# A change to a kernel

A Trainium2 kernel in Tile. Each change is traced through the code before it is run; then its result is given, and at the end why.

## The kernel

This version passes the check below. Parts that the changes do not touch are left out, as marked.

~~~python
from contextlib import ExitStack
import concourse.bass as bass
import concourse.tile as tile
from concourse import bass_isa, mybir
from concourse.masks import make_identity
from concourse._compat import with_exitstack
F32 = mybir.dt.float32
F32R = mybir.dt.float32r
BF16 = mybir.dt.bfloat16
I32 = mybir.dt.int32
I8 = mybir.dt.int8
I16 = mybir.dt.int16
# ... lines 13 to 17 left out
P = 128
R = 128
TAIL = 64
TILES = 4
# ... lines 22 to 52 left out
):
    nc = tc.nc
    N, D = x_in.shape
    H, _, O = w2.shape
    NC = -(-N // R)
    NF = D // P
    O1 = O + 1
    last_rows = N - (NC - 1) * R
    assert last_rows <= TAIL and TAIL + last_rows <= R
    def rows(c):
        return min(R, N - c * R)
    def move(engine, dst, src):
        if dst.shape[0] == last_rows:
            cut = last_rows // 16 * 16
            engine.dma_start(dst[:cut], src[:cut])
            return engine.dma_start(dst[cut:], src[cut:])
        return engine.dma_start(dst, src)
    sizes = [4, 4, 4, 4, 3, 3]
    assert sum(sizes) == NC
# ... lines 72 to 76 left out
    EARLY = NC // 2
    WG = KMAX * R
    def width(cs):
        return min(N, (cs[-1] + 1) * R) - cs[0] * R
# ... lines 81 to 83 left out
    dram = ctx.enter_context(tc.tile_pool(name="dram", bufs=1, space=DRAM))
# ... lines 85 to 139 left out
    corners = [
        (slice(0, last_rows), slice(0, HALF)),
        (slice(TAIL, TAIL + last_rows), slice(HALF, D)),
# ... lines 143 to 159 left out
    def norm(xc, n, scalar=False):
# ... lines 161 to 165 left out
        nc.scalar.activation(rs[:n], mv[:n, 1:2], AF.Sqrt, bias=eps[:n], scale=1.0)
        nc.vector.reciprocal(rs[:n], rs[:n])
        hn = common.tile([P, D], F32, name="hn", tag="t", bufs=3)
        if scalar:
# ... lines 170 to 173 left out
            nc.scalar.activation(hn[:n], xc[:n], AF.Relu, bias=shift[:n], scale=rs[:n])
# ... lines 175 to 308 left out
    assert NC % 2 == 0
# ... lines 310 to 322 left out
    def matmuls(acc, parts, weight, k, m):
        q = 2 if m < NC - 1 else 1
        for i in range(q):
            nc.tensor.matmul(
                acc[:R],
                weight[:, k * R : (k + 1) * R],
# ... lines 329 to 332 left out
    def aggregate(weight_of, parts, before, after, lead=2, ahead=()):
        units = [(g, m) for g in range(len(spans)) for m in range(NC)]
        weight, loaded, acc = {}, {}, {}
        def make(i):
            g, m = units[i]
            weight[i] = weight_of(m, spans[g])
        def multiply(i):
            g, m = units[i]
# ... lines 341 to 344 left out
            for k, c in enumerate(cs):
                matmuls(acc[c], parts[m], weight[i], k, m)
            del weight[i]
# ... lines 348 to 358 left out
        staged(len(units), (0, make), (lead, multiply))
        for c in spans[-1]:
            after(c, acc.pop(c), loaded.pop(c))
    x1 = dram.tile([N, D], F32, name="x1")
    x2 = dram.tile([N, D], F32, name="x2")
    x3 = dram.tile([N, D], F32, name="x3")
    s3 = dram.tile([N, D], F32, name="s3")
    rT = dram.tile([H, NC * R], F32, name="rT")
    with ExitStack() as ring_ctx:
# ... lines 368 to 392 left out
        with tc.tile_pool(name="l0", bufs=2) as wk, ExitStack() as ctx_l0:
            units = [(g, m) for g in range(len(groups)) for m in range(NC)]
            tiles, acc, sums, xs = {}, {}, {}, {}
            pairs, by_rows = {}, {}
            def load0(i):
                g, m = units[i]
# ... lines 399 to 405 left out
                wide = min(gw + P - R, N - c0)
# ... lines 407 to 414 left out
            def fenced(stage):
                def fn(i):
                    with ExitStack() as behind:
# ... lines 418 to 420 left out
                        for ins in (*fences.values(), *early):
                            behind.enter_context(tc.issue_after(ins))
                        stage(i)
                return fn
            def count0(i):
                g, m = units[i]
# ... lines 427 to 473 left out
            def sign0(i):
                g, m = units[i]
                n, gw = rows(m), width(groups[g])
                ar, cum, two = tiles[i]
                nc.scalar.activation(
# ... lines 479 to 482 left out
                    scale=-1.0,
# ... lines 484 to 486 left out
            def multiply0(i):
                g, m = units[i]
# ... lines 489 to 533 left out
            def invert_late(i):
                g, m = units[i]
                if g < len(groups) - 1 and m == NC - 3:
                    invert0(g)
            def evict_late(i):
                g, m = units[i]
                if g < len(groups) - 1 and m == NC - 1:
                    evict0(i)
            def evict0(i):
                g = units[i][0]
                nrm = sums.pop(g)
                for k, c in enumerate(groups[g]):
# ... lines 546 to 556 left out
                    else:
                        ins = nc.scalar.activation(r[:n], po[:n], AF.Relu, scale=nrm[:n, k])
                        fences["act"] = ins.ins
                    eng = nc.gpsimd if g < len(groups) - 1 else nc.vector
                    eng.tensor_tensor(xc[:n], xc[:n], r[:n], ALU.add)
                    sums1[c] = xc
            def save0(i):
                g, m = units[i]
# ... lines 565 to 580 left out
            fusion = Fusion(ctx_l0.enter_context(tc.tile_pool(name="fusion", bufs=1)))
            pieces_at = {}
            def at(i, fn, *args):
                pieces_at.setdefault(i, []).append((fn, args))
            for i in range(2):
                first_unit = (1 + 2 * i) * NC
                at(first_unit - 10, fusion.load, i)
                steps = [(fusion.turn, i, f) for f in range(NF) if i]
                steps += [(fusion.multiply, i, f, k) for f in range(NF) for k in range(NF)]
                for g, own in enumerate((steps[: len(steps) // 2], steps[len(steps) // 2 :])):
                    for n, step in enumerate(own):
                        at(first_unit + g * NC + 2 + n * (NC - 5) // len(own), *step)
                for k in range(NF):
                    at(first_unit + (4 if i else -4) + k, fusion.add, i, k)
            at(5 * NC + 2, fusion.close)
            def fuse0(i):
                for fn, args in pieces_at.pop(i, ()):
                    with ExitStack() as behind:
                        if "dve" in fences:
                            behind.enter_context(tc.issue_after(fences["dve"]))
                        fn(*args)
            first = [first_dense(lag, fn) for lag, fn in dense(x_in, product0, rows_of=paired)]
            staged(
                len(units),
# ... lines 605 to 615 left out
            assert not pieces_at
# ... lines 617 to 621 left out
        wk = ring_ctx.enter_context(tc.tile_pool(name="l1", bufs=1, side="right"))
# ... lines 623 to 648 left out
        nc.vector.tensor_scalar(last, last, float(N), 0.5, op0=ALU.add, op1=ALU.mult)
# ... lines 650 to 666 left out
        def turn(c):
            g, k = where[c]
            own = slice(k * R, k * R + P)
# ... lines 670 to 672 left out
                )
            ends = wk.tile([P, P], I16, name="ends", bufs=4)
            with tc.issue_after(loads[min(c + 4, NC - 1)]):
                nc.sync.dma_start(ends, packed[g][NC * R // 2 - P :, own], transpose=True)
            turned[c] = ends
        def finish(c):
            g, k = where[c]
            ends = turned.pop(c)
            nc.vector.tensor_copy(
                vT[g][:, k, (NC - 2) * R : NC * R].rearrange("p (e r) -> p e r", e=2),
                ends[:, P - R :].bitcast(mybir.dt.uint8).rearrange("p (r e) -> p e r", e=2),
            )
            nc.vector.memset(vT[g][:, k, N:], 1)
            if c == NC - 1:
                move(nc.sync, vT[g][TAIL : TAIL + last_rows, k, :], vT[g][:last_rows, k, :])
        def product1(c, xc, hT, size):
            n = rows(c)
            pn = ps.tile([P, D], F32, name="nb_ps", tag="ps")
            any_product(c, pn, hT, wn, size)
            h1[c] = halves(ring, pn, c)
            po = ps.tile([P, D], F32, name="line_ps", tag="ps")
            any_product(c, po, hT, wl, size)
            y = common.tile([P, D], F32, name="y", tag="t", bufs=3)
            for own in corners if c == NC - 1 else [(slice(0, n), slice(0, D))]:
                nc.vector.tensor_tensor(y[own], po[own], bl[own], ALU.add)
                nc.vector.scalar_tensor_tensor(
                    y[own], y[own], SLOPE1, y[own], op0=ALU.mult, op1=ALU.max
                )
                nc.gpsimd.tensor_tensor(xc[own], xc[own], y[own], ALU.add)
                move(nc.scalar, x1[c * R : c * R + n, own[1]], xc[own])
        def save_last(c):
            if c < len(groups[-1]):
                save1(groups[-1][c])
        staged(NC, *stages1, done=len(AHEAD))
        w2s = weights.tile([P, NF, H, O], F32, name="w2s", tag="w")
        for f in range(NF):
            nc.sync.dma_start(w2s[:, f], w2[:, f * P : (f + 1) * P, :].rearrange("h p o -> p h o"))
        def weight1(m, cs):
            kt = wk.tile([R, WG], F32R, name="kt", bufs=5)
            nc.vector.scalar_tensor_tensor(
                by_chunk(kt, cs),
                lastr[:, cs[0] * R : (cs[-1] + 1) * R].rearrange("p (c r) -> p c r", r=R),
                index[:R, m : m + 1],
                pattern(m, cs),
                op0=ALU.is_ge,
                op1=ALU.mult,
            )
            return kt
        def after1(c, acc, xc):
            n = rows(c)
            y = common.tile([P, D], F32, name="y", tag="t", bufs=3)
            nc.vector.scalar_tensor_tensor(
                y[:n], acc[:n], rcnt[:n, c : c + 1], bn[:n], op0=ALU.mult, op1=ALU.add
            )
            nc.vector.scalar_tensor_tensor(
                y[:n], y[:n], SLOPE1, y[:n], op0=ALU.mult, op1=ALU.max
            )
            eng = nc.vector if c in spans[-1] else nc.gpsimd
            eng.tensor_tensor(xc[:n], xc[:n], y[:n], ALU.add)
            sums1[c] = xc
            if c not in spans[-1]:
                save2(c)
        wmax = const.tile([P, 2], F32, name="wmax")
        def before1(c):
            if c == 2 * KMAX:
                for i, op in enumerate((ALU.max, ALU.min)):
                    nc.vector.tensor_reduce(
                        wmax[:, i : i + 1], w2s.rearrange("p f h o -> p (f h o)"), AX.X, op
                    )
            return load_x(x1, c)
        stages2 = dense(
            x2,
            lambda *args: product2(*args),
            False,
            [(3, lambda c: save_last2(c)), (4, lambda c: sums2(c)), (6, lambda c: rows2(c))],
            scalar=True,
        )
        ahead = [(m, emit_step, step, NC, stages2) for step, m in enumerate(AHEAD)]
        aggregate(weight1, h1, before1, after1, lead=4, ahead=ahead)
    BY_SIDE = [m for m in range(NC - 1) if m % 5 != 2]
# ... lines 753 to 759 stand in the diff
    assert all((hi - lo) % 4 == 0 for _, lo, hi in units)
    middle = [units[u][0] for u in range(2, len(units) - 2)]
    def in_tails(u, m):
        return m == NC - 1 and units[u][0] in middle
    steps = [
        (u, m)
        for u in range(len(units))
        for m in ((NC - 1, *range(NC - 1)) if 1 < u < len(units) - 1 else range(NC))
    ]
    def by_side(u, m):
        return 1 < u < len(units) - 1 and m in BY_SIDE
    whd = dram.tile([N, D], F32, name="whd")
    avT = dram.tile([D, N], F32, name="avT")
    sumT = dram.tile([NS, N], F32, name="sumT")
    late = ctx.enter_context(tc.tile_pool(name="late", bufs=1))
    f12 = late.tile([P, NC, 2 * H], F32, name="f12")
    nc.gpsimd.memset(f12, 0.0)
    er = late.tile([R, NC, H], F32, name="er")
    at_ctx = ctx.enter_context(ExitStack())
    at = at_ctx.enter_context(tc.tile_pool(name="att", bufs=1, reuse_waits="tile"))
    ef = at.tile([R, NC, H], F32, name="ef")
    ec = at.tile([R, NC, H], F32, name="ec")
    eb = at.tile([R, NC, H], F32, name="eb")
    parts = at.tile([R, NC * H * 8 + S], BF16, name="parts")
    nc.gpsimd.memset(parts, 0.0)
    parts_of = parts[:, : NC * H * 8].rearrange("p (m h k) -> p m h k", h=H, k=8)
    parts2 = at.tile([R, len(BY_SIDE), 2, H, 3], BF16, name="parts2")
    nc.gpsimd.memset(parts2, 0.0)
    one6 = at.tile([R, S], F32, name="one6")
    nc.gpsimd.memset(one6, 0.0)
    nc.gpsimd.memset(one6[:, 6:7], 1.0)
    row, weight, wh, whs, acc, sides, made, scaled = {}, {}, {}, {}, {}, {}, [], {}
    def load_row1(h, lo, hi):
        if lo == 0:
            row[h] = at.tile([R, N], F32, name="rb", bufs=2)
        src = rT[h : h + 1, lo:hi]
        nc.sync.dma_start(
            row[h][:, lo:hi],
            bass.AP(tensor=src.tensor, offset=src.offset, ap=[[0, R], [1, hi - lo]]),
        )
    LINES = len(middle) * last_rows
    assert LINES <= P
    def lines_of(h):
        i = middle.index(h)
        return slice(i * last_rows, (i + 1) * last_rows)
    def load_tails():
        g, k = where[NC - 1]
        for i, h in enumerate(middle):
            own = lines_of(h)
            src = rT[h : h + 1, :N]
            nc.sync.dma_start(
                tails_row[own],
                bass.AP(tensor=src.tensor, offset=src.offset, ap=[[0, last_rows], [1, N]]),
            )
            nc.sync.dma_start(tails_v[own], vT[g][:last_rows, k, :N])
            nc.sync.dma_start(tails_f[own, :1], f12[:last_rows, NC - 1, H + h : H + h + 1])
            nc.sync.dma_start(
                tails_w[own, i, :O], whd[(NC - 1) * R :, h * O : (h + 1) * O]
            )
            nc.sync.dma_start(tails_w[own, i, O:], one6[:last_rows])
    def exp_tails():
        f = tails_f[:LINES]
        nc.scalar.activation(f[:, 1:2], f[:, :1], AF.Exp)
        nc.scalar.activation(f[:, 2:3], f[:, :1], AF.Exp, scale=SLOPE2 - 1.0)
        nc.scalar.activation(tails_w[:LINES], tails_w[:LINES], AF.Copy, scale=f[:, 1:2])
    def make_tails():
        nc.vector.scalar_tensor_tensor(
            tails_row[:LINES],
            tails_row[:LINES],
            tails_f[:LINES, 2:3],
            tails_v[:LINES],
            op0=ALU.max,
            op1=ALU.mult,
        )
    GROUP = 3
    def load_wh(s):
        u = steps[s][0]
        h = units[u][0]
        t = at.tile([R, GROUP, O], F32, name="wh", bufs=3)
        ms = [m for v, m in steps[s : s + GROUP] if v == u and not in_tails(u, m)]
        full = [m for m in ms if m < NC - 1]
        k = len(full)
        for j, m in enumerate(sorted(ms)):
            wh[u, m] = t[:, j]
        if k:
            src = whd[full[0] * R : (full[0] + k) * R, h * O : (h + 1) * O]
            nc.sync.dma_start(t[:, :k], src.rearrange("(k p) o -> p k o", p=R))
        if k < len(ms):
            src = whd[(NC - 1) * R :, h * O : (h + 1) * O]
            nc.sync.dma_start(t[:last_rows, k], src)
    def scale(s):
        u, m = steps[s]
        h, q = units[u][0], rows(m)
        if in_tails(u, m):
            whs[s] = tails_w[:LINES, middle.index(h)]
            return
        t = at.tile([R, O + S], F32, name="whs", bufs=4)
        by = ef[:q, m, h : h + 1]
        ins = nc.scalar.activation(t[:q, :O], wh.pop((u, m))[:q], AF.Copy, scale=by)
        if not by_side(u, m):
            ins = nc.scalar.activation(t[:q, O:], one6[:q], AF.Copy, scale=by)
        scaled[s] = ins.ins
        whs[s] = t[:q]
    def make(s):
        u, m = steps[s]
        h, lo, hi = units[u]
        q = rows(m)
        g, k = where[m]
        if in_tails(u, m):
# ... lines 869 to 875 stand in the diff
            ec[:q, m, h : h + 1],
            vT[g][:q, k, lo:hi],
            op0=ALU.max,
            op1=ALU.mult,
        )
        weight[s] = t[:q]
        made.append(ins.ins)
    def compare(s):
        u, m = steps[s]
        h, lo, hi = units[u]
        q = rows(m)
        if by_side(u, m):
            b = at.tile([R, N], BF16, name="b", bufs=2)
            nc.scalar.activation(
                b[:q, : hi - lo],
                weight[s][:, : hi - lo],
                AF.Sigmoid,
                bias=eb[:q, m, h : h + 1],
                scale=STEEP,
            )
            sides[s] = b
    l2p = ctx.enter_context(ExitStack())
    pp = l2p.enter_context(tc.tile_pool(name="l2p", bufs=2, side="right", reuse_waits="tile"))
    arows = weights.tile([P, NF, D], F32, name="arows", tag="w")
    ar = [load_row(None, a, None, into=arows[:, i]) for i, a in enumerate((a1, a2))]
    products, firsts = {}, {}
    def product2(c, xc, hT, n):
        po = ps.tile([P, D], F32, name="wh_ps", tag="ps")
        any_product(c, po, hT, w2s.rearrange("p f h o -> p f (h o)"), n)
        wh = pp.tile([R, D], F32, name="wh", bufs=3)
        if c == NC - 1:
            for own in corners:
                nc.scalar.copy(wh[:n, own[1]], po[own])
        else:
            nc.scalar.copy(wh[:n], po[:n])
        move(nc.sync, whd[c * R : c * R + n, :], wh[:n])
        for i in range(2):
            t = products[c, i] = pp.tile([R, H, O], F32, name="wh_a", bufs=4)
            eng = nc.gpsimd if i else nc.vector
            ins = eng.tensor_tensor(
                t[:n].rearrange("p h o -> p (h o)"), wh[:n], ar[i][:n], ALU.mult
            )
            if i == 0:
                firsts[c] = ins.ins
            else:
                nc.gpsimd.tensor_tensor(
                    t[:n, :, : O // 2], t[:n, :, : O // 2], t[:n, :, O // 2 :], ALU.add
                )
    def sums2(c):
        n = rows(c)
        f = small.tile([P, 2, H], F32, name="f")
        with tc.issue_after(firsts[min(c + 1, NC - 1)]):
            for i in range(2):
                t = products.pop((c, i))
                nc.vector.tensor_reduce(f[:n, i, :], t[:n, :, : O // (1 + i)], AX.X, ALU.add)
        nc.vector.tensor_scalar(
            f12[:n, c, :],
            f[:n].rearrange("p i h -> p (i h)"),
            F_MAX + 1.0,
            -F_MAX - 1.0,
            op0=ALU.min,
            op1=ALU.max,
        )
# ... lines 939 to 947 stand in the diff
        nc.scalar.activation(ef[:, cs], f12[:R, cs, H:], AF.Exp)
        nc.scalar.activation(ec[:, cs], f12[:R, cs, H:], AF.Exp, scale=SLOPE2 - 1.0)
    def split(first, end):
        cs = slice(first, end)
        nc.scalar.mul(eb[:, cs], ec[:, cs], -STEEP * ABOVE)
        rest = common.tile([P, D], F32, name="rest", tag="t", bufs=3)
        rest = rest[:R, : (end - first) * H].rearrange("p (m h) -> p m h", h=H)
        for i in range(2):
            e = ef[:, cs]
            if i:
                nc.vector.tensor_tensor(rest, ec[:, cs], e, ALU.mult)
                e = rest
            for k in range(3):
                part = parts_of[:, cs, :, 3 * i + k]
                nc.scalar.copy(part, e)
                if k < 2:
                    nc.vector.tensor_tensor(rest, e, part, ALU.subtract)
                    e = rest
        for i, heads in enumerate((slice(1, H), slice(1, H - 1))):
            kinds = sorted({m % 5 for m in BY_SIDE})
            for r in kinds:
                ms = [m for m in BY_SIDE if m % 5 == r and first <= m < end]
                src = parts_of[:, ms[0] : ms[-1] + 1 : 5, heads, 3:6]
                at_i = [BY_SIDE.index(m) for m in ms]
                assert at_i == list(range(at_i[0], at_i[-1] + 1, len(kinds)))
# ... lines 973 to 979 stand in the diff
            if c == end - 1:
                exps_nodes(slice(first, end))
            for n in range(2):
                if first <= first + 2 * (c - end + 1) + n < end and c >= end - 1:
                    row2(first + 2 * (c - end + 1) + n)
        if c == EARLY - 1:
            exps2(slice(0, EARLY))
        if c == EARLY + 1:
            load_row1(*units[0])
            split(0, EARLY)
        if c == LATE:
# ... lines 991 to 997 stand in the diff
            save2(spans[-1][c])
    staged(NC, *stages2, done=len(AHEAD))
    l2p.close()
    tails_ctx = ctx.enter_context(ExitStack())
    tails = tails_ctx.enter_context(
        tc.tile_pool(name="tails", bufs=1, side="right", reuse_waits="tile")
    )
    tails_row = tails.tile([P, N], F32, name="tails_row")
    tails_v = tails.tile([P, N], mybir.dt.uint8, name="tails_v")
    tails_w = tails.tile([P, len(middle), O + S], F32, name="tails_w")
    nc.gpsimd.memset(tails_w, 0.0)
    tails_f = tails.tile([P, 3], F32, name="tails_f")
    kept3, l3_weights = {}, []
    def load3(c):
        n, cols = rows(c), slice(c * R, c * R + rows(c))
        aT = e3.tile([P, NF, R], F32, name="aT")
        sT = e3.tile([NS, R], F32, name="sT")
        at_cols = [0]
        if c == NC - 1:
            nc.gpsimd.memset(aT, 0.0)
            nc.gpsimd.memset(sT, 1.0)
            at_cols.append(TAIL)
        for j in at_cols:
            nc.sync.dma_start(
                aT[:, :, j : j + n], avT[:, cols].rearrange("(k p) n -> p k n", p=P)
            )
            nc.sync.dma_start(sT[:, j : j + n], sumT[:, cols])
        kept3[c] = load_x(x2, c, twice=True), aT, sT
    def turn3(c):
        xc, aT, sT = kept3[c]
        pr = ps.tile([P, 2, H], F32, name="sums_ps", tag="ps")
        nc.tensor.matmul(pr[:R], sT, mix[:NS], start=True, stop=True)
        pt = ps.tile([P, H, O], F32, name="av_ps", tag="ps")
        flat = pt.rearrange("p h o -> p (h o)")
        for k in range(NF):
            nc.tensor.transpose(flat[:R, k * P : (k + 1) * P], aT[:, k, :], ident)
        rs = e3.tile([R, H, 1], F32, name="rs")
        nc.vector.tensor_tensor(rs[:, :, 0], er[:, c], pr[:R, 0], ALU.mult)
        nc.vector.tensor_tensor(rs[:, :, 0], rs[:, :, 0], pr[:R, 1], ALU.add)
        nc.vector.tensor_scalar(rs[:, :, 0], rs[:, :, 0], TINY, None, op0=ALU.max)
        nc.vector.reciprocal(rs[:, :, 0], rs[:, :, 0])
        y = e3.tile([R, H, O], F32, name="y3")
        nc.vector.tensor_tensor(y, pt[:R], rs.to_broadcast([R, H, O]), ALU.mult)
        kept3[c] = xc, y.rearrange("p h o -> p (h o)")
    def elu3(c):
        xc, y = kept3[c]
        z = e3.tile([R, D], F32, name="z3")
        nc.gpsimd.tensor_scalar(z, y, 0.0, None, op0=ALU.min)
        nc.vector.scalar_tensor_tensor(xc[:R], y, 0.0, xc[:R], op0=ALU.max, op1=ALU.add)
        th = e3.tile([R, D], F32, name="th3", bufs=1)
        nc.scalar.activation(th, z, AF.Tanh, scale=0.5)
        nc.scalar.activation(z, z, AF.Exp)
        nc.vector.scalar_tensor_tensor(z, z, 1.0, th, op0=ALU.add, op1=ALU.mult)
        nc.vector.tensor_tensor(xc[:R], xc[:R], z, ALU.add)
        kept3[c] = xc
    def save3(c):
        n = rows(c)
        move(nc.scalar, x3[c * R : c * R + n, :], kept3[c][0][:n])
    def normalize3(c):
        kept3[c] = kept3[c], norm(kept3[c], R)
    def transpose3(c):
        kept3[c] = kept3[c][0], relu_T(kept3[c][1], R)
    def pieces(w):
        k = -(-w // 512)
        cuts = [round(i * w / k) for i in range(k + 1)]
        return list(zip(cuts, cuts[1:]))
    def sizes_of(u):
        _, lo, hi = units[u]
        return (hi - lo) // 2, (hi - lo) // 4
    def four(out, size, operands, s):
        for p, (a, b) in zip(out, pieces(size)):
            for j, (lhsT, rhs, part) in enumerate(operands):
                nc.tensor.matmul(
                    p[j * S : (j + 1) * S, : b - a],
                    lhsT,
                    rhs[:, part * size + a : part * size + b],
                    start=(s % NC == 0),
                    stop=(s % NC == NC - 1),
                )
    def multiply(s):
        u, m = steps[s]
        half, quarter = sizes_of(u)
        if s % NC == 0:
            acc[u] = [
                [ps.tile([P, 512], F32, name=name, tag="ps") for _ in pieces(w)]
                for name, w in (("av", half), ("sums", quarter))
            ]
        t, w = weight.pop(s), whs.pop(s)
        cols = [w[:, a : a + S] for a in range(0, O + S, S)]
        four(acc[u][0], half, [(cols[j % 2], t, j // 2) for j in range(4)], s)
        if not by_side(u, m):
            four(acc[u][1], quarter, [(cols[2], t, j) for j in range(4)], s)
    def multiply_sides(s):
        if s in sides:
            u, m = steps[s]
            h, q = units[u][0], rows(m)
            b = sides.pop(s)[:q]
            at_col = (m * H + h) * 8
            w = parts[:q, at_col : at_col + S]
            four(acc[u][1], sizes_of(u)[1], [(w, b, j) for j in range(4)], s)
    def evict(u, which):
        h, lo, hi = units[u]
        size = sizes_of(u)[which]
        dst, height, step = (sumT, 7, S) if which else (avT, O, O)
        for p, (a, b) in zip(acc[u][which], pieces(size)):
            tag, bufs = ("x", XBUFS) if (lo, hi) == (0, N) and which == 0 else ("t", 3)
            t = common.tile([P, D], F32, name="out", tag=tag, bufs=bufs)
            nc.scalar.copy(t[:, : b - a], p[:, : b - a])
            for j in range(P // step):
                nc.sync.dma_start(
                    dst[h * height : (h + 1) * height, lo + j * size + a : lo + j * size + b],
                    t[j * step : j * step + height, : b - a],
                )
    fourths = [0, cut // 2, cut, (cut + N) // 2, N]
    counted, masks = [], {}
    def pieces_of(j):
        return pieces(fourths[j + 1] - fourths[j])
    def mask(i, j):
        m = BY_SIDE[i]
        q = rows(m)
        g, k = where[m]
# ... lines 1119 to 1125 stand in the diff
        nc.scalar.copy(t[:q, :n], vT[g][:q, k, own])
    def count_neighbors(i):
        m = BY_SIDE[i]
        q = rows(m)
        if i == 0:
            counted.extend(
                ps.tile([P, 512], F32, name="adj_sums", tag="ps") for _ in pieces_of(0)
            )
        for n, p in enumerate(counted):
            for j in range(4):
                a, b = pieces_of(j)[n]
                nc.tensor.matmul(
                    p[j * S : j * S + 3 * H, : b - a],
                    parts2[:q, i, j // 2].rearrange("p h k -> p (h k)"),
                    masks[i, j][:q, a:b],
                    start=(i == 0),
                    stop=(i == len(BY_SIDE) - 1),
                )
        if i < len(BY_SIDE) - 1:
            return
        for n, p in enumerate(counted):
            t = common.tile([P, D], F32, name="out", tag="t", bufs=3)
            for j in range(4):
                a, b = pieces_of(j)[n]
                own = slice(j * S, j * S + 3 * H)
                nc.scalar.copy(t[own, : b - a], p[own, : b - a])
                nc.sync.dma_start(
                    sumT[7 * H :, fourths[j] + a : fourths[j] + b], t[own, : b - a]
                )
    def spread_nodes():
        nc.sync.dma_start(er[TAIL : TAIL + last_rows, NC - 1], er[:last_rows, NC - 1])
    def load_l3_weights():
        for i, name in enumerate(("wfs", "wfn")):
            l3_weights.append(load_weight(weights, fused[i], name, tag="w"))
# ... lines 1160 to 1172 stand in the diff
    behind(30, spread_nodes)
    for u in range(2, len(units)):
        if units[u][1] == 0:
            behind(max(1, u - 1) * NC + 2, load_row1, units[u][0], 0, N)
    for u in range(len(units)):
        behind((u + 1) * NC - 1, evict, u, 0)
        behind(min((u + 1) * NC, len(steps) - 1), evict, u, 1)
    for i in range(len(BY_SIDE)):
        first = 1 + 39 * i // 16
        for j in range(4):
            behind(first + j // 2, mask, i, j)
        behind(first + 2, count_neighbors, i)
    for at_step, fn, c in (
        (16, load3, 0),
        (15, load3, 1),
        (9, turn3, 0),
        (8, load3, 2),
        (8, elu3, 0),
        (6, normalize3, 0),
        (6, save3, 0),
        (6, turn3, 1),
        (5, load3, 3),
        (2, transpose3, 0),
        (2, turn3, 2),
        (1, load3, 4),
    ):
        behind(len(steps) - at_step, fn, c)
    for s in range(len(steps)):
        if s == (len(units) - 3) * NC + 1:
            tails_ctx.close()
            e3_ctx = ctx.enter_context(ExitStack())
            e3 = e3_ctx.enter_context(
                tc.tile_pool(name="e3", bufs=2, side="right", reuse_waits="tile")
            )
        if s + 6 < len(steps) and (s + 6) % NC % GROUP == 0:
# ... lines 1208 to 1214 stand in the diff
        multiply_sides(s - 1)
        for fn, args in plan.pop(s, ()):
            if fn in (load_l3_weights, spread_nodes, split):
                with tc.issue_after(made[s]):
                    fn(*args)
            elif fn is mask:
                with tc.issue_after(scaled[s + 2]), tc.issue_after(made[s]):
                    fn(*args)
            else:
                fn(*args)
    assert not plan
    at_ctx.close()
    with ExitStack() as stack:
        margin = stack.enter_context(tc.tile_pool(name="margin", bufs=1))
        margin.tile([P, 112], F32, name="margin")
        ring = stack.enter_context(tc.tile_pool(name="ring3", bufs=NC - 1, reuse_waits="tile"))
        b3 = ring.tile([P, D], F32, name="b3", bufs=1)
        nc.sync.dma_start(
            b3, bass.AP(tensor=bias3.tensor, offset=bias3.offset, ap=[[0, P], [1, D]])
        )
        h3 = {}
        wself, wnb = l3_weights
        def nb3(c):
            pn = ps.tile([P, D], F32, name="nb3_ps", tag="ps")
            any_product(c, pn, kept3[c][1], wnb, R)
            h3[c] = halves(ring, pn, c)
        def self3(c):
            n = rows(c)
            po = ps.tile([P, D], F32, name="self_ps", tag="ps")
            any_product(c, po, kept3.pop(c)[1], wself, R)
            y = common.tile([P, D], F32, name="y", tag="t", bufs=3)
            for own in corners if c == NC - 1 else [(slice(0, n), slice(0, D))]:
                ins = nc.vector.tensor_tensor(y[own], po[own], b3[own], ALU.add)
                move(nc.scalar, s3[c * R : c * R + n, own[1]], y[own])
            return ins.ins
        def do(fn, c):
            if c < NC:
                fn(c)
        elu3(1)
        normalize3(1)
        save3(1)
        elu3(2)
        for c in range(NC):
            nb3(c)
            if c:
                do(transpose3, c + 1)
            do(turn3, c + 3)
            do(normalize3, c + 2)
            do(save3, c + 2)
            do(elu3, c + 3)
            do(load3, c + 5)
            final = self3(c)
            if c == 0:
                transpose3(1)
        e3_ctx.close()
        wk = stack.enter_context(
            tc.tile_pool(name="l3", bufs=2, side="right", reuse_waits="tile")
        )
        def weight3(m, cs):
            kt = wk.tile([R, WG], F32R, name="kt3", bufs=3)
            nc.vector.tensor_copy(by_chunk(kt, cs), pattern(m, cs))
            return kt
        def judge():
            bad = const.tile([P, 7], F32, name="bad")
            nc.gpsimd.memset(squares[TAIL:, NC - 1], 0.0)
            nc.vector.tensor_reduce(
                bad[:, 0:1], squares.rearrange("p c g -> p (c g)"), AX.X, ALU.add
            )
            nc.vector.tensor_reduce(bad[:, 1:2], deg, AX.X, ALU.add)
            nc.vector.tensor_tensor(bad[:, 0:1], bad[:, 0:1], bad[:, 1:2], ALU.subtract)
            nc.vector.tensor_reduce(bad[:, 2:3], deg, AX.X, ALU.min)
            nc.vector.tensor_scalar(bad[:, 2:3], bad[:, 2:3], 0.5, None, op0=ALU.is_lt)
            for i, (op, over, sign) in enumerate(((ALU.max, ALU.is_gt, 1), (ALU.min, ALU.is_lt, -1))):
                f = bad[:, 3 + i : 4 + i]
                nc.vector.tensor_reduce(f, f12.rearrange("p c h -> p (c h)"), AX.X, op)
                nc.vector.tensor_scalar(f, f, sign * F_MAX, None, op0=over)
                nc.vector.tensor_scalar(
                    bad[:, 5 + i : 6 + i], wmax[:, i : i + 1], sign * W_MAX, None, op0=over
                )
            nc.vector.tensor_reduce(bad[:, 1:2], bad[:, 2:], AX.X, ALU.max)
# ... lines 1295 to 1297 left out
            nc.vector.tensor_scalar(
                differ[:, 0:1], pv[:1, 0:1], float(N - P * NC), None, op0=ALU.not_equal
# ... lines 1300 to 1342 left out
):
    nc = tc.nc
    N, D = x_in.shape
    H, _, O = w2.shape
    NC = -(-N // P)
    GW = 512
    NF = D // P
    JPG = GW // P
    def rows(c):
        return min(P, N - c * P)
    groups = [
        (g * GW, min(GW, N - g * GW), list(range(g * JPG, min(NC, (g + 1) * JPG))))
        for g in range(-(-N // GW))
# ... lines 1356 to 1373 left out
    vT = [xpool.tile([P, len(cs), N], I8, name=f"vT{g}") for g, (_, _, cs) in enumerate(groups)]
# ... lines 1375 to 1382 left out
    def norm_relu(c, dst):
# ... lines 1384 to 1389 left out
        nc.scalar.activation(sd[:n], mv[:n, 1:2], AF.Sqrt, bias=eps[:n], scale=1.0)
# ... lines 1391 to 1418 left out
    with tc.tile_pool(name="l0c", bufs=1) as cp, tc.tile_pool(name="l0w", bufs=2) as wk, tc.tile_pool(
        name="l0acc", bufs=1, space=PSUM
    ) as pacc, tc.tile_pool(name="l0ps", bufs=2, space=PSUM) as ps:
        w0s = load_weight(cp, w0, "w0s")
        for g, (g0, gw, cs) in enumerate(groups):
            sup = [pacc.tile([P, GW], F32, name=f"sup{f}") for f in range(NF)]
            part = wk.tile([P, GW], F32, name="part")
            for m in range(NC):
# ... lines 1427 to 1445 left out
                mask = wk.tile([P, GW], BF16, name="mask")
                nc.vector.tensor_scalar(mask[:n, :gw], a[:n, :gw], 0.0, None, op0=ALU.is_gt)
                cum = wk.tile([P, GW], F32, name="cum")
                nc.vector.tensor_tensor_scan(
                    cum[:n, :gw],
                    mask[:n, :gw],
                    mask[:n, :gw],
# ... lines 1453 to 1461 left out
                nc.vector.scalar_tensor_tensor(
                    v[:n, :gw], mask[:n, :gw], PRESENT - ABSENT, v[:n, :gw], op0=ALU.mult, op1=ALU.add
# ... lines 1464 to 1479 left out
            for j, c in enumerate(cs):
# ... lines 1481 to 1497 left out
                nc.scalar.activation(r[:k], po[:k], AF.Relu, scale=nrm[:k])
# ... lines 1499 to 1506 left out
    def aggregate(wk, pacc, g, level, after=None):
# ... lines 1508 to 1533 left out
    with tc.tile_pool(name="l1c", bufs=1) as cp, tc.tile_pool(name="l1w", bufs=2) as wk, tc.tile_pool(
        name="l1acc", bufs=1, space=PSUM
    ) as pacc, tc.tile_pool(name="l1ps", bufs=2, space=PSUM) as ps:
# ... lines 1537 to 1573 left out
    with tc.tile_pool(name="l2c", bufs=1) as cp:
# ... lines 1575 to 1584 left out
        with tc.tile_pool(name="l2p", bufs=1) as pp, tc.tile_pool(name="l2pw", bufs=2) as wk, tc.tile_pool(
# ... lines 1586 to 1636 left out
        NPC = 2
# ... lines 1638 to 1640 left out
        with tc.tile_pool(name="l2w", bufs=1) as wk, tc.tile_pool(
            name="l2acc", bufs=2, space=PSUM
        ) as pacc, tc.tile_pool(name="l2ps", bufs=4, space=PSUM) as ps:
            def width(cs):
                return min(N, (cs[-1] + 1) * P) - cs[0] * P
# ... lines 1646 to 1690 left out
            def pieces(w):
                cut = -(-(-(-w // P)) // NPC) * P
                return [(p, p * cut, min(w, (p + 1) * cut)) for p in range(NPC)]
            def weigh_step(item, ab, bb, acc, m):
# ... lines 1695 to 1697 left out
                nc.scalar.activation(t[:n, :w], bb[:n, :w], AF.Identity, bias=f2s[:n, m, hd : hd + 1], scale=1.0)
# ... lines 1699 to 1713 left out
            def finish(item, acc):
# ... lines 1715 to 1740 left out
                for k, q, n in runs(cs):
                    s = slice(k, k + q)
# ... lines 1743 to 1748 left out
                    nc.scalar.activation(th[:n, s], e[:n, s], AF.Tanh, scale=0.5)
# ... lines 1750 to 1782 left out
    with tc.tile_pool(name="l3h", bufs=1) as hp3, tc.tile_pool(name="l3c", bufs=1) as cp, tc.tile_pool(
        name="l3w", bufs=1
    ) as wk, tc.tile_pool(name="l3acc", bufs=1, space=PSUM) as pacc, tc.tile_pool(
        name="l3ps", bufs=1, space=PSUM
    ) as ps:
# ... lines 1788 to 1798 left out
        for g, (g0, gw, cs) in enumerate(groups):
            agg = aggregate(wk, pacc, g, PRESENT)
            aggT = mean(wk, ps, agg, g, rdeg)
            for j, c in enumerate(cs):
# ... lines 1803 to 1808 left out
                ):
# ... lines 1810 to 1820 left out
                    for o in range(NF):
                        nc.scalar.activation(
                            t[:, o, :k], pf[:, o, :k], AF.Identity, bias=b[:, o : o + 1], scale=1.0
# ... lines 1824 to 1840 left out
def kernel_body(tc: tile.TileContext, *args: bass.AP):
    nc = tc.nc
    with tc.tile_pool(name="verdict", bufs=1) as pool:
# ... lines 1844 to 1854 left out
def kernel(**inputs):
# ... lines 1856 to 1868 left out
    args.append(nc.dram_tensor("out_x", shape, F32, kind="ExternalOutput").ap())
# ... lines 1870 to 1873 left out
~~~

## The check

Each version is built for the chip and then run in the instruction-level simulator with its race detector on. The run must end, and the outputs must be finite and agree with the reference within bounds. A version can fail by a data race, a semaphore race, a deadlock, NaN or inf, wrong values, a read of memory that it has not written, or a refusal by the build. The simulator fills memory that was never written with NaN and refuses most reads of bytes that still belong to an earlier tile. Tile gives a tile its slot at its first write; tiles of one tag take their slots in the order in which the code first writes them, while other ready work may be reordered; a deadlock over slots is found when the kernel is built.

## Change 1, to the kernel above

~~~diff
--- before.py
+++ after.py
@@ -753,7 +753,8 @@
     STEEP = 2.0**62
     ABOVE = 1.0 + 2.0**-21
     S = 32
-    cut = EARLY * R // 8 * 8
+    cut = N // 2 // 8 * 8
+    assert cut <= EARLY * R and 2 * cut <= N
     units = [(h, 0, N) for h in range(H)]
     units[-1:] = [(H - 1, 0, cut), (H - 1, cut, N)]
     units[:1] = [(0, 0, cut), (0, cut, N)]
@@ -869,7 +870,12 @@
             weight[s] = tails_row[:LINES]
             made.append(made[-1])
             return
-        t = at.tile([R, N], F32, name="t2", bufs=TILES)
+        if u == 0 and m % 2:
+            t = weight[s - 1, cut]
+        else:
+            t = at.tile([R, N], F32, name="t2", bufs=TILES)
+            if u == 0:
+                weight[s, cut] = t[:, cut:]
         ins = nc.vector.scalar_tensor_tensor(
             t[:q, : hi - lo],
             row[h][:q, lo:hi],
@@ -939,9 +945,10 @@
     def row2(c):
         pf = ps.tile([P, R], F32, name="f_ps", tag="ps")
         nc.tensor.transpose(pf[:H], er[:, c], ident[:R, :R])
-        r = at.tile([H, R], F32, name="row", bufs=2)
+        r = at.tile([H, R], F32, name="row", bufs=4)
         nc.scalar.copy(r, pf[:H])
-        nc.scalar.dma_start(rT[:, c * R : (c + 1) * R], r)
+        eng = nc.scalar if c < EARLY else nc.sync
+        eng.dma_start(rT[:, c * R : (c + 1) * R], r)
     def exps_nodes(cs):
         nc.scalar.activation(er[:, cs], f12[:R, cs, :H], AF.Exp, scale=1.0 - SLOPE2)
     def exps2(cs):
@@ -973,7 +980,7 @@
                 nc.scalar.copy(
                     parts2[:, at_i[0] : at_i[-1] + 1 : len(kinds), i, heads], src
                 )
-    LATE = NC - 5
+    LATE = EARLY + 1
     early_rows = [(0, EARLY // 2 + 1), (EARLY // 2 + 1, EARLY)]
     def rows2(c):
         for first, end in early_rows:
@@ -991,7 +998,8 @@
             load_wh(0)
             load_wh(GROUP)
         if LATE < c <= LATE + 3:
-            scale(len(made))
+            scale(len(whs))
+        if LATE < c <= LATE + 2 * TILES:
             make(len(made))
     def save_last2(c):
         if c < len(spans[-1]):
@@ -1119,7 +1127,7 @@
         own = slice(fourths[j], fourths[j + 1])
         n = own.stop - own.start
         if j == 3 and m >= EARLY:
-            t = masks[i, j] = tails.tile([P, fourths[1]], BF16, name="mask", bufs=2)
+            t = masks[i, j] = tails.tile([P, N - fourths[3]], BF16, name="mask", bufs=2)
             nc.vector.tensor_copy(t[:q, :n], vT[g][:q, k, own])
             return
         t = masks[i, j] = common.tile([P, D], F32, name="x", bufs=XBUFS).bitcast(BF16)
@@ -1160,13 +1168,13 @@
     plan = {}
     def behind(s, fn, *args):
         plan.setdefault(s, []).append((fn, args))
-    behind(4, exps_nodes, slice(EARLY, NC))
-    behind(4, exps2, slice(EARLY, NC))
+    behind(5, exps_nodes, slice(EARLY, NC))
+    behind(5, exps2, slice(EARLY, NC))
     for c in range(EARLY, NC):
-        behind(4 + (c - EARLY) // 2, row2, c)
-    behind(10, load_row1, *units[1])
-    behind(9, split, EARLY, NC)
-    behind(12, load_tails)
+        behind(6 + (c - EARLY) // 2, row2, c)
+    behind(12, load_row1, *units[1])
+    behind(11, split, EARLY, NC)
+    behind(14, load_tails)
     behind(30, exp_tails)
     behind(36, make_tails)
     behind(30, load_l3_weights)
@@ -1208,7 +1216,8 @@
             load_wh(s + 6)
         if s + 3 < len(steps):
             scale(s + 3)
-            make(s + 3)
+        while len(made) <= min(s + (5 if len(made) < NC else 3), len(steps) - 1):
+            make(len(made))
         if s + 1 < len(steps):
             compare(s + 1)
         multiply(s)
~~~

### Trace

1. The hunks in order.
- H1: `cut` becomes `N // 2 // 8 * 8`. Touches `units`, `fourths`, PSUM piece counts of `av`, `sums`, `adj_sums`.
- H2: in unit 0, odd steps reuse columns `cut:` of the previous step's `t2` tile (tag `t2`, 4 slots). New dict key `(s, cut)`.
- H3: the `row` tile of `row2` gets 4 buffers. The store to `rT` moves to `nc.sync` for `c >= EARLY`.
- H4: `LATE = EARLY + 1`.
- H5: `scale(len(whs))` for three chunks, `make` for eight chunks, inside `rows2`.
- H6: the `mask` tile in `tails` has width `N - fourths[3]`.
- H7: plan steps move: exps to 5, `row2` to 6..11, `load_row1` to 12, `split` to 11, `load_tails` to 14.
- H8: `make` runs 5 steps ahead while `len(made) < NC`, then 3.

2. Numbers. `sum(sizes) = 22 = NC`, `EARLY = 11`, `EARLY * R = 1408`. N is not printed; 2688 < N <= 2752. The old `cut` is 1408. The new one is 1344 to 1376. Taking N = 2708 as a working case: `cut = 1354 // 8 * 8 = 1352`, `N - cut = 1356`, divisible by 4. Both new asserts hold: 1352 <= 1408 and 2704 <= N. `cut` is a multiple of 8, so the `% 4` assert depends on N as before.

3. H1, PSUM pieces. Unit 0: half 676 gives 2 pieces, quarter 338 gives 1. Unit 1: half 678 gives 2, quarter 339 gives 1. Before: 704/352 and 650/325, the same counts. `fourths = [0, 676, 1352, 2030, 2708]`, widths 676, 676, 678, 678, each 2 pieces of at most 339 columns, inside a 512-column bank. `pieces_of(j)[n]` has n = 0, 1 for every j. `parts2[..., j // 2]` splits at `cut`, matching the units. The copy `t[:q, :n]` into a bf16 view of `[P, D]` needs 678 <= 2D; `evict` already places 2708/2/3 = 451 columns into D, so 2D exceeds it.

4. H6. Does the mask hold j = 3? Its width is `fourths[4] - fourths[3]` = 678 = `N - fourths[3]`. The old width 676 would be short; the new line is exact.

5. H2, views. Even m writes `t[:q, :cut]`. Odd m writes `t[:, cut:][:q, :cut]`, columns 1352..2704, inside N by `2 * cut <= N`. In unit 0, `steps` runs `range(NC)`, so s = m and `weight[s - 1, cut]` was set by the even step before. m = 21 uses `q = last_rows` rows of step 20's tile; `weight[s] = t[:q]` is read by `four` only at columns below `cut` of the view, all written. `by_side` is false for u < 2, so `compare` reads nothing here. The halves are disjoint, and the tile's release follows all accessors, multiply(s) and multiply(s + 1).

6. H4/H5, reads inside `rows2`. `LATE = 12`. At c = 12, `load_row1(*units[0])` and `split(0, 11)` are traced first, then `load_wh(0)`, `load_wh(3)`, reading `whd` chunks 0..5. `rows2` lags by 6, so `product2` has stored those. `row2` for chunks 0..5 runs at c = 5, 6, 7 and for 6..10 at c = 10, 11, 12, ahead of the load in the same call; columns up to 1408 cover `lo:hi = 0:1352`. `scale` runs at c = 13, 14, 15 with `len(whs)` = 0, 1, 2, reading `ef` chunks 0..2 from `exps2(slice(0, EARLY))` at c = 10. `make` runs at c = 13..20, steps 0..7, reading `ec[:, 0..7]`, written at c = 10. c = 20 is below NC, so all eight occur.

7. Slots of `t2` in `rows2`. Steps 0, 2, 4, 6 allocate four tiles, equal to `TILES = 4`. None needs a release before the main loop. `whs` takes 3 of 4 slots, `wh` 2 of 3; these counts match the old three scale calls.

8. H8, lookahead by hand. `len(made)` starts at 8. s = 0, 1, 2: bound 5, 6, 7, no make. s = 3: make(8), a fifth tile, needing the slot of steps 0/1, whose multiplies were traced at s = 0, 1. In general make(s + 5) with s odd needs the tile of steps s - 3, s - 2, already traced. s = 16: make(21); length 22, bound becomes 19. make(22) comes at s = 19; the live tiles are then (18,19), (20,21), 22, and it takes the slot of (14,15). s = 20: make(23) takes that of (16,17). s = 21: make(24) takes that of (18,19). s = 22: make(25) takes that of (20,21), released by multiply(21). After that at most four tiles, of steps s..s+3, are live. At the end the `min` with `len(steps) - 1` stops at the last step. `made[s]` always exists when the plan uses it.

9. H7, are second-half values written before their first read? `exps2(slice(11, 22))` is traced at the end of s = 5. make(11) comes at s = 6 (6 + 5), reading `ec[:, 11]`, after it. At s = 5 make(10) reads only the early half. scale(11) comes at s = 8. `row2(c)` reads `er[:, c]` at steps 6..11 (c = 21 gives 6 + 5), after `exps_nodes` at 5. `load_row1(0, cut, N)` at 12 reads `rT` columns 1352..N, all stored by step 11; the first reader is make(22) at s = 19. It writes columns of `row[0]` disjoint from unit 0's `0:cut`. `load_tails` at 14 follows step 11. `load_row1` for head 1 at `NC + 2` = 24 is unchanged.

10. `split(11, 22)` at step 11 against the masks and counts. `count_neighbors(i)` runs at `3 + 39 * i // 16`. `BY_SIDE` = 0,1,3,4,5,6,8,9,10,11,...; m = 11 is i = 9, step 3 + 21 = 24, well after 11. `multiply_sides` first reads `parts` in unit 2, step 44 on. The `issue_after(made[11])` edge points at a DVE instruction traced at s = 6, backward in program order, so it forms no cycle.

11. H3. DMAs into `rT` from the ACT and SP queues write disjoint column blocks, and the later loads read a `dram` pool tile whose accesses Tile tracks. A plain float32 copy is legal on SP. Could the SP queue block? A `row2` store waits on an ACT copy, a transpose and a `ps` slot. During steps 6..11 `ps` holds 3 accumulators and 2 `adj_sums` tiles, as with the old steps 4..9. The pool size is left out. Two more `row` buffers add 2 x 512 bytes a partition; the total cannot be formed.

12. Lifetimes. `t2` tiles now take slots from c = 13 rather than c = 18, still inside the open `att` pool and beside `l2p`, whose footprint is unchanged. The mask changes from 704 to 678 bf16 columns, smaller.

13. Weighing. No printed line shows a fault certain on any schedule. The riskiest new access is make(11) reading `ec[:, 11]` at s = 6, closed by `behind(5, exps2, slice(EARLY, NC))`. Next is the eight early makes on four slots, closed by the pairing in `if u == 0 and m % 2`. Residual risk lies in SBUF space and in slot ordering by the scheduler. The version is expected to pass.

Verdict before the run: it passes the check (chance of passing: 82 in 100).

### Result

The version passed the check. It also gave the right result on a Trainium2 chip.

## Why change 1 passed

A near version read memory that it had not written, or went out of bounds:

~~~text
RuntimeError: Attempt to read data for sbuf tensor ec_5941 (id: 1140) accessed memory that's potentially conflicting with
  - bn_3504 (line 133, id: 732)
~~~

From that version to this one:

~~~diff
--- before.py
+++ after.py
@@ -1169,6 +1169,6 @@
     def behind(s, fn, *args):
         plan.setdefault(s, []).append((fn, args))
-    behind(6, exps_nodes, slice(EARLY, NC))
-    behind(6, exps2, slice(EARLY, NC))
+    behind(5, exps_nodes, slice(EARLY, NC))
+    behind(5, exps2, slice(EARLY, NC))
     for c in range(EARLY, NC):
         behind(6 + (c - EARLY) // 2, row2, c)
@@ -1217,5 +1217,5 @@
         if s + 3 < len(steps):
             scale(s + 3)
-        while len(made) <= min(s + (6 if len(made) < NC else 3), len(steps) - 1):
+        while len(made) <= min(s + (5 if len(made) < NC else 3), len(steps) - 1):
             make(len(made))
         if s + 1 < len(steps):
~~~

The tightest spot is the second half of `ec`. `exps2(slice(0, EARLY))` covers chunks 0..10; chunks 11..21 are written by `exps2(slice(EARLY, NC))` from the plan, which runs at the end of a trip, after the `while` loop of `make`. In unit 0 step equals chunk, so make(11) is the first to read `ec[:q, m, h : h + 1]` with m = 11.

With lookahead 5 it is traced at s = 6 (6 + 5 = 11), and `behind(5, exps2, slice(EARLY, NC))` was traced at the end of s = 5. The write precedes the read in program order, so Tile makes the read wait for it.

The near version had lookahead 6 and `behind(6, ...)`. There make(11) falls at s = 5 (5 + 6 = 11), while the write is traced only at the end of s = 6. The message fits: `ec_5941` was read where the bytes still belonged to `bn_3504`. It does not name the reading instruction; in the printed code the only reads of that half of `ec` traced ahead of the write are make(11) at s = 5 and make(12) at s = 6.

The rule comes from the code and the message: a reader traced before its writer is not ordered behind it. Either edit alone would still put make(11) ahead of the plan entry (not run): both at s = 5, or both at s = 6.

The trace in hindsight. Step 9 decided it: make(11) at s = 6 against `exps2` at the end of s = 5.

Steps 2 to 5 rested on the assumed N = 2708, step 3 on an unprinted D, steps 6 and 11 on left-out lines (the definition of `staged`, the `ps` size), step 10 on the scheduler. The pass settles the open doubts on SBUF space, the `t2` slots and the SP queue stores: the build found room and no slot cycle.

To carry over. When a change lengthens a software-pipeline lookahead or moves a deferred write, compute the trip at which the first reader of the late-written slice is traced and the trip, and position within it, at which the write is traced; the write must come strictly earlier in program order.
